# A change to a kernel

A Trainium2 kernel in raw Bass. Each change is traced through the code before it is run; then its result is given, and at the end why.

## The inputs

From the reference program:

~~~python
kernel_name = 'mk_early_fusion_d2_tok_img512_r4_bf597b'
~~~

The reference program's inputs, by name, type and shape:

~~~text
x: float32 [16, 3, 196, 196]
txt: float32 [16, 128, 128]
L0_tok_W: float32 [128, 588]
L0_tok_b: float32 [128]
L0_tok_token: float32 [1, 128]
L0_tok_pos: float32 [197, 128]
L0_attn_Wq: float32 [128, 128]
L0_attn_Wk: float32 [128, 128]
L0_attn_Wv: float32 [128, 128]
L0_attn_W1: float32 [16, 256]
L0_attn_b1: float32 [16]
L0_attn_W2: float32 [1, 16]
L0_attn_b2: float32 [1]
L0_ffn_router_w: float32 [128, 8]
L0_ffn_router_b: float32 [8]
L0_ffn_W1: float32 [8, 128, 512]
L0_ffn_b1: float32 [8, 512]
L0_ffn_W2: float32 [8, 512, 128]
L0_ffn_b2: float32 [8, 128]
L1_attn_mask: bool [512, 512]
L1_attn_padding_mask: bool [4, 512]
L1_attn_wq: float32 [128, 128]
L1_attn_bq: float32 [128]
L1_attn_wk: float32 [128, 128]
L1_attn_bk: float32 [128]
L1_attn_wv: float32 [128, 128]
L1_attn_bv: float32 [128]
L1_attn_wg: float32 [128, 128]
L1_attn_bg: float32 [128]
L1_attn_wo: float32 [128, 128]
L1_attn_bo: float32 [128]
L1_attn_fc1_w: float32 [512, 128]
L1_attn_fc1_b: float32 [512]
L1_attn_fc2_w: float32 [128, 512]
L1_attn_fc2_b: float32 [128]
L1_attn_ln_ffn_g: float32 [512]
L1_attn_ln_ffn_b: float32 [512]
L1_attn_n0_g: float32 [128]
L1_attn_n0_b: float32 [128]
L1_attn_n1_g: float32 [128]
L1_attn_n1_b: float32 [128]
L1_ffn_gate_w: float32 [16, 128]
L1_ffn_expert_bias: float32 [16]
L1_ffn_shared_gate_up: float32 [256, 128]
L1_ffn_shared_down: float32 [128, 128]
L1_ffn_expert_gate_up: float32 [16, 256, 128]
L1_ffn_expert_down: float32 [16, 128, 128]
~~~

## The kernel

This version passes the check below. Parts that the changes do not touch are left out, as marked.

~~~python
import math
from contextlib import ExitStack
import numpy as np
import concourse.bass as bass
from concourse import mybir
FP32 = mybir.dt.float32
FP32R = mybir.dt.float32r
U32 = mybir.dt.uint32
ALU = mybir.AluOpType
ACT = mybir.ActivationFunctionType
AX = mybir.AxisListType
B = 16
D = 128
N_PATCH, S_IMG, S_TXT = 14, 197, 128
S = S_IMG + S_TXT
P = 128
NC = (S + P - 1) // P
SP = NC * P
LAST = S - (NC - 1) * P
S2 = S + S % 2
ROWS = [P] * (NC - 1) + [LAST]
KT, KR = 5, 118
E0, F0 = 8, 512
FC = F0 // P
E1, F1 = 16, 128
NH, HD = 8, 16
# ... lines 27 to 29 left out
FF = 512
# ... lines 31 to 35 left out
    def __init__(self, sem, per, start=0):
        self.sem, self.per, self.start = sem, per, start
    def at(self, b, k):
        return b * self.per + k + self.start
def need(eng, sig, b, k, alone=None):
    v = sig.at(b, k)
    if not (isinstance(v, int) and v <= 0):
        eng.wait_ge(sig.sem, v)
        if alone is not None:
            eng.sem_inc(alone.sem, 1)
# ... lines 46 to 55 left out
def program(nc, t, out, stop=None):
    ctx = ExitStack()
    with ctx:
        def sb(name, shape, dt=FP32):
            return ctx.enter_context(nc.sbuf_tensor(name, shape, dt))
        def signal(name, per=1, start=0):
            return Signal(ctx.enter_context(nc.semaphore(name)), per, start)
        h_all = sb("h_all", [P, B * SP])
        OW = D + NH
        v_all = sb("v_all", [P, B * SP])
        src_d = nc.dram_tensor("src_d", (B, P, SP), FP32, kind="Internal").ap()
        g_d = nc.dram_tensor("g_d", (B, P, SP), FP32, kind="Internal").ap()
        o_d = nc.dram_tensor("o_d", (B, P, NC * OW), FP32, kind="Internal").ap()
        src_saved, g_saved, o_saved = signal("src_saved", 16), signal("g_saved", 16), signal("o_saved", 16)
        ident = sb("ident", [P, P])
# ... lines 71 to 101 stand in the diff
        base_in, tok_row_in, consts, ident_step = (signal(n) for n in ("base_in", "tok_row_in", "consts", "ident_step"))
        consts_v, setup_v, setup_pe = signal("consts_v"), signal("setup_v"), signal("setup_pe")
# ... lines 104 to 111 left out
        def token_stats(x, st, mv, link):
            nc.vector.sem_inc(waited.sem, 1)
# ... lines 114 to 116 left out
            nc.vector.sem_inc(waited.sem, 1)
# ... lines 118 to 120 left out
        with ExitStack() as l0:
            def sb0(name, shape, dt=FP32):
                return l0.enter_context(nc.sbuf_tensor(name, shape, dt))
            b1 = sb0("b1", [P, E0 * FC])
            b2 = sb0("b2", [E0, D])
            rw = sb0("rw", [P, E0])
            rb = sb0("rb", [P, E0])
# ... lines 128 to 137 left out
            bkvg = sb0("bkvg", [P, 3 * D])
            wq1 = sb0("wq1", [P, D])
            bq1 = sb0("bq1", [P, 1])
            bd = sb0("bd", [P, D])
# ... lines 142 to 148 stand in the diff
            kv_st = sb0("kv_st", [P, OW]); ksum = sb0("ksum", [P, 1])
            patch = sb0("patch", [KR, KT, S_IMG])
            xf = sb0("xf", [P, SP]); xfT = sb0("xfT", [P, SP])
            st_f = sb0("st_f", [P, NC, 6]); mv_f = sb0("mv_f", [P, NC, 2]); ve_f = sb0("ve_f", [P, NC]); rs_f = sb0("rs_f", [P, NC])
            qT = sb0("qT", [P, SP]); qTs = sb0("qTs", [P, SP]); kT = sb0("kT", [P, S])
            v_sb = sb0("v_sb", [P, NC, D])
# ... lines 155 to 161 stand in the diff
            top = sb0("top", [P, NC, 8]); tidx = sb0("tidx", [P, NC, 8], U32); tidf = sb0("tidf", [P, NC, 2])
            wsum = sb0("wsum", [P, NC]); winv = sb0("winv", [P, NC]); wt = sb0("wt", [P, NC, 2])
            eq = sb0("eq", [P, 2, NC, E0]); cp = sb0("cp", [P, 2, NC, E0])
            sc_ps, h_ps, y_ps, r_ps = banks[2:4], banks[4:6], banks[6], banks[7]
            misc_full, misc_free = signal("misc_full", 5), signal("misc_free", 5)
# ... lines 167 to 172 left out
            nmax_ok, exp_ok = signal("nmax_ok"), signal("exp_ok")
            lg_ok, ex_ok, comb_ok, in_ok = signal("lg_ok"), signal("ex_ok"), signal("comb_ok"), signal("in_ok")
            hid_full, hid_ok = signal("hid_full", E0 * FC), signal("hid_ok", E0 * FC, 2)
            y_full, y_free = signal("y_full", E0, 2), signal("y_free", E0, 1)
            a_chain, f_chain, m_chain = signal("a_chain", 3), signal("f_chain", 2), signal("m_chain", 12)
            l0_done = signal("l0_done")
            r_chain, rvar_ok, rrstd_ok = signal("r_chain", 3), signal("rvar_ok"), signal("rrstd_ok")
# ... lines 180 to 185 stand in the diff
            block = l0.enter_context(nc.Block())
            @block.sync
            def _(sp):
# ... lines 189 to 192 left out
                sp.dma_start(base_add[:, 0, :], t["L0_tok_b"].partition_broadcast(P)).then_inc(base_in.sem, 16)
                sp.dma_start(base_add[:, 1, :], t["L0_tok_b"].partition_broadcast(P)).then_inc(w_tok.sem, 16)
                sp.wait_ge(base_in.sem, 16)
                sp.dma_start(base_add[0:1, 0, :], t["L0_tok_token"]).then_inc(w_tok.sem, 16)
                sp.wait_ge(consts_v.sem, 1)
# ... lines 198 to 201 left out
                for dst, src in ((w1q[:], t["w1q"]), (w1k[:], t["w1k"]), (hb1[:], t["b1a"]), (w2s[:], t["w2a"])):
                    sp.dma_start(dst, src).then_inc(w_att.sem, 16)
# ... lines 204 to 228 stand in the diff
            def _(pool):
                nc.gpsimd.memset(neghalf[:], -0.5).then_inc(consts.sem, 1)
                nc.gpsimd.memset(ident[:], 0.0).then_inc(ident_step.sem, 1)
                nc.gpsimd.iota(iota[:], pattern=[[1, 16]], base=0, channel_multiplier=0, allow_small_or_imprecise_dtypes=True)
                pool.wait_ge(ident_step.sem, 1)
                nc.gpsimd.affine_select(out=ident[:], in_=ident[:], compare_op=ALU.not_equal, fill=1.0, base=0,
                                        pattern=[[-1, P]], channel_multiplier=1).then_inc(consts.sem, 1)
                def step(att, front, ret):
# ... lines 237 to 250 left out
                    if ret is not None:
                        nc.gpsimd.tensor_copy(v_all[:, bass.ds(ret * SP, SP)].rearrange("p (c d) -> p c d", c=NC), v_st[:, :, 0:D])\
# ... lines 253 to 258 left out
                pool.sem_inc(parts_free.sem, parts_free.start)
# ... lines 260 to 270 left out
            def _(pe):
# ... lines 272 to 293 left out
                def front(b, slot):
                    if slot == (5, 0) and not (isinstance(b, int) and b == 0):
                        tokens(b)
                    if slot == (6, 0):
                        need(pe, xf_ok, b, 1)
                        m = claim_f(b, 1)
                        for c in range(NC):
                            last = nc.tensor.transpose(m[:, c * P:(c + 1) * P], xf[:, c * D:(c + 1) * D], ident[:])
# ... lines 302 to 334 left out
                def attend(b, slot):
                    if slot in SLOTS:
                        score_groups(b, *SLOTS[slot])
                    if slot == (6, 0):
                        need(pe, exp_ok, b, 1)
# ... lines 340 to 346 stand in the diff
                        m = claim(b, 3)
                        for qc in range(NC):
                            for kc in range(NC):
                                last = nc.tensor.matmul(m[:, qc * D:(qc + 1) * D], pT[0:ROWS[kc], kc, qc * P:(qc + 1) * P],
                                                        v_sb[0:ROWS[kc], kc, :], start=(kc == 0), stop=(kc == NC - 1))
                        last.then_inc(misc_full.sem, 1)
                    if slot == (7, 1):
                        need(pe, xn_ok, b, 1)
                        m = claim(b, 4)
                        for c in range(NC):
                            last = nc.tensor.transpose(m[:, c * P:(c + 1) * P], xn[:, c * D:(c + 1) * D], ident[:])
                        last.then_inc(misc_full.sem, 1)
                def router(b):
                    need(pe, in_ok, b, 1)
                    for c in range(NC):
                        last = nc.tensor.matmul(misc[1][:, c * E0:(c + 1) * E0], xTm[:, c * P:(c + 1) * P], rw[:], start=True, stop=True)
                    last.then_inc(m_full.sem, 1)
                def up(b, e, half):
                    if e == 0:
# ... lines 366 to 373 stand in the diff
                    for c in range(NC):
                        for f in range(FC):
                            last = nc.tensor.matmul(y_ps[:, c * D:(c + 1) * D], hid[:, e % 2, f, c * P:(c + 1) * P], w2[:, e, f, :],
                                                    start=(f == 0), stop=(f == FC - 1))
                    last.then_inc(y_full.sem, 1)
                def biases(b, k):
                    if k == 0:
                        need(pe, comb_ok, b, 1)
                        for c in range(NC):
                            last = nc.tensor.transpose(misc[0][0:E0, c * P:(c + 1) * P], combm[:, c, 0:E0], ident[:])
                        last.then_inc(m_full.sem, 1)
                    if k == 1:
                        need(pe, m_free, b, 2)
                        for c in range(NC):
                            last = nc.tensor.matmul(misc[1][:, c * D:(c + 1) * D], combT[:, c * P:(c + 1) * P], b2[:], start=True, stop=True)
                        last.then_inc(m_full.sem, 1)
                def retain(b, slot):
                    if slot == (1, 1):
                        need(pe, src_ok, b, 1)
                        need(pe, r_free, b, 0)
                        for c in range(NC):
                            last = nc.tensor.transpose(r_ps[:, c * P:(c + 1) * P], src_st[:, c * D:(c + 1) * D], ident[:])
# ... lines 396 to 400 left out
                    if slot == (5, 1):
                        need(pe, r_free, b, 4)
                        nc.tensor.matmul(r_ps[:, 0:S], wq1[:], srcT[:, 0:S], start=True, stop=True)
                        for c in range(NC):
                            last = nc.tensor.matmul(r_ps[:, S:S + D + 1], k_st[0:ROWS[c], c, :], v_st[0:ROWS[c], c, :],
# ... lines 406 to 412 left out
                def step(moe, att, fro, ret):
                    for e in range(E0):
# ... lines 415 to 429 left out
                    if moe is not None:
                        down(moe, E0 - 1)
                pe.sem_inc(y_full.sem, y_full.start)
# ... lines 433 to 435 left out
                pe.wait_ge(w_att.sem, 16 * 8)
                pe.wait_ge(consts_v.sem, 2)
# ... lines 438 to 444 stand in the diff
                step(B - 2, B - 1, None, B - 3)
                step(B - 1, None, None, B - 2)
# ... lines 447 to 449 left out
            def _(act):
                def attend(b, slot):
                    n = 2 * slot[0] + slot[1] + 1
                    for g in range(*SLOTS.get((n // 2, n % 2), (0, 0))):
# ... lines 454 to 459 left out
                        nc.scalar.activation(th[:, g % NTH, :], hk[:], ACT.Tanh, bias=hq[:, g:g + 1]).then_inc(tanh_ok.sem, 1)
                    if slot == (5, 0):
# ... lines 462 to 468 stand in the diff
                    nc.scalar.activation(ex[:], lg[:], ACT.Exp).then_inc(ex_ok.sem, 1)
                def gelu(b, e, half):
                    need(act, y_full, b, e - 1)
                    for f in (2 * half, 2 * half + 1):
                        need(act, hid_full, b, FC * e + f + 1)
                        nc.scalar.activation(hid[:, e % 2, f, 0:S], h_ps[f % 2][:, 0:S], ACT.Gelu, bias=b1[:, e * FC + f:e * FC + f + 1])\
                            .then_inc(hid_ok.sem, 1)
                def step(moe, att):
                    for e in range(E0):
# ... lines 478 to 483 left out
                                attend(att, (e, k))
                act.sem_inc(hid_ok.sem, hid_ok.start)
# ... lines 486 to 491 stand in the diff
                step(B - 1, None)
            @block.vector
            def _(dve):
                dve.sem_inc(y_free.sem, y_free.start)
                nc.vector.memset(h_all[64:P, :].rearrange("p (b c d) -> p b c d", b=B, c=NC)[:, :, NC - 1, :], 0.0).then_inc(consts_v.sem, 1)
                nc.vector.memset(ones[:], 1.0)
                nc.vector.memset(qT[:, S:SP], 0.0)
                nc.vector.memset(qTs[:, S:SP], 0.0)
# ... lines 500 to 506 stand in the diff
                    .then_inc(consts_v.sem, 1)
                dve.wait_ge(consts_v.sem, 3)
                dve.wait_ge(txt_in.sem, 32)
                dve.wait_ge(consts.sem, 2)
                def attend(b, slot, link):
# ... lines 512 to 518 stand in the diff
                        need(dve, sc_free, b, NC)
                        nc.vector.tensor_scalar(nmax[:], smax[:], -1.0, None, ALU.mult).then_inc(nmax_ok.sem, 1)
                    if slot == (6, 0):
                        for kc in range(NC):
                            need(dve, misc_full, b, kc + 1)
                            nc.vector.tensor_copy(pT[0:ROWS[kc], kc, :], misc[kc % 2][0:ROWS[kc], 0:SP]).then_inc(misc_free.sem, 1)
                    if slot == (6, 1):
                        need(dve, exp_ok, b, 1)
                        link(nc.vector.reciprocal(rinv[:], rsum[:]))
                        need(dve, misc_full, b, 4)
                        for c in range(NC):
                            last = nc.vector.scalar_tensor_tensor(h1(b, c), misc[1][:, c * D:(c + 1) * D], rinv[:, c:c + 1], h1(b, c), ALU.mult, ALU.add)
# ... lines 531 to 534 left out
                    if slot == (7, 0):
                        need(dve, rstd_ok, b, 1)
                        for c in range(NC):
                            last = nc.vector.tensor_scalar(xn[:, c * D:(c + 1) * D], h1(b, c), mv[:, c, 0:1], rs[:, c:c + 1],
                                                           ALU.subtract, ALU.mult)
                        last.then_inc(xn_ok.sem, 1)
# ... lines 541 to 549 stand in the diff
                        m = sc_ps[1]
                        nc.vector.tensor_tensor(h1(b, 0), m[:, 0:D], base[:, 0, :], ALU.add)
                        rows = S_IMG - P
# ... lines 553 to 557 left out
                    if slot == (5, 1):
                        need(dve, frstd_ok, b, 1)
                        for c in range(NC):
                            last = nc.vector.tensor_scalar(xf[:, c * D:(c + 1) * D], h1(b, c), mv_f[:, c, 0:1], rs_f[:, c:c + 1],
                                                           ALU.subtract, ALU.mult)
# ... lines 563 to 566 left out
                    if slot == (6, 1):
# ... lines 568 to 571 left out
                        nc.vector.tensor_scalar(qTs[:, 0:S], sc_ps[1][:, 0:S], SCALE, None, ALU.mult).then_inc(f_free.sem, 1)
# ... lines 573 to 577 left out
                    if slot == (7, 1):
# ... lines 579 to 583 left out
                        dve.sem_inc(hbias_ok.sem, 1)
                def bc(x, n):
                    return x.unsqueeze(2).broadcast_to([P, NC, n])
                def logits(b, link):
                    need(dve, m_full, b, 1)
                    m3 = misc[1][:, 0:NC * E0].rearrange("p (c e) -> p c e", c=NC)
# ... lines 590 to 593 left out
                    nc.vector.tensor_tensor(lg[:], lg[:], bc(lmax[:], E0), ALU.subtract).then_inc(lg_ok.sem, 1)
                def route(b, link):
# ... lines 596 to 599 left out
                    dve.sem_inc(waited.sem, 1)
# ... lines 601 to 603 left out
                    dve.sem_inc(waited.sem, 1)
# ... lines 605 to 620 left out
                    nc.vector.tensor_tensor(combm[:, :, 0:E0], cp[:, 0], cp[:, 1], ALU.add).then_inc(comb_ok.sem, 1)
                def biases(b, k):
                    need(dve, m_full, b, 2 + k)
                    if k == 0:
                        nc.vector.tensor_copy(combT[:], misc[0][0:E0, 0:SP]).then_inc(m_free.sem, 1)
# ... lines 626 to 639 left out
                def retain(b, slot, rlink):
                    if slot == (0, 0):
                        need(dve, y_free, b, E0, waited)
# ... lines 643 to 654 left out
                    for c in range(NC):
                        if slot == (c + 3, 0):
# ... lines 657 to 661 left out
                            nc.vector.tensor_tensor(g_st[:, c, :], r_ps[:, 2 * D:3 * D], bkvg[:, 2 * D:], ALU.add).then_inc(r_free.sem, 1)
                            if c == NC - 1:
                                need(dve, r_free, b, 4)
                                dve.sem_inc(kvg_ok.sem, 1)
                    if slot == (6, 0):
# ... lines 667 to 669 left out
                        nc.vector.tensor_tensor(kv_st[:, 0:D], r_ps[:, S:S + D], bd[:], ALU.mult)
                        nc.vector.tensor_scalar(kv_st[:, D:], bd8[:], ksum[:], None, ALU.mult).then_inc(r_free.sem, 1)
                    if slot == (7, 0):
# ... lines 673 to 676 left out
                        dve.sem_inc(o_ok.sem, 1)
                def step(moe, att, fro, ret):
                    link, flink, mlink, rlink = Chain(dve, a_chain, att), Chain(dve, f_chain, fro), Chain(dve, m_chain, moe), Chain(dve, r_chain, ret)
                    for e in range(E0):
# ... lines 681 to 696 left out
                    if moe is not None:
                        add_expert(moe, E0 - 1)
# ... lines 699 to 702 left out
                        flink.end(f_chain.per)
                    if ret is not None:
# ... lines 705 to 710 stand in the diff
                step(B - 2, B - 1, None, B - 3)
                step(B - 1, None, None, B - 2)
                step(None, None, None, B - 1)
                dve.wait_ge(y_free.sem, y_free.at(B, 0))
                dve.wait_ge(w_moe.sem, 16 * 4)
        if stop == "l0":
            fin = signal("fin")
            with nc.Block() as block:
                @block.sync
                def _(sp):
                    for b in range(B):
                        for c in range(NC):
                            sp.dma_start(out[b, c * P:c * P + ROWS[c], :], h_all[0:ROWS[c], b * SP + c * P:b * SP + (c + 1) * P]).then_inc(fin.sem, 16)
                    sp.wait_ge(fin.sem, 16 * B * NC)
            return
# ... lines 726 to 731 stand in the diff
            wdn = sb1("wdn", [P, E1 + 1, D])
            lnb_w = sb1("lnb_w", [P, FC, P])
            o_in = sb1("o_in", [P, NC * OW]); g_in = sb1("g_in", [P, SP]); src_in = sb1("src_in", [P, SP])
            qk_sum = sb1("qk_sum", [P, NC, NH]); qk_abs = sb1("qk_abs", [P, NC, NH]); den = sb1("den", [P, NC, NH]); rden = sb1("rden", [P, NC, NH])
            og = sb1("og", [P, NC, NH, HD]); sq = sb1("sq", [P, NC, NH, HD])
            gsum = sb1("gsum", [P, NC, NH]); gmean = sb1("gmean", [P, NC, NH]); gss = sb1("gss", [P, NC, NH])
            gve = sb1("gve", [P, NC, NH]); grs = sb1("grs", [P, NC, NH])
            sg = sb1("sg", [P, SP]); oT = sb1("oT", [P, SP])
            x_pre = sb1("x_pre", [P, NC, D]); x1 = sb1("x1", [P, NC, D]); x1c = sb1("x1c", [P, NC, D]); x1T = sb1("x1T", [P, S])
            ff = sb1("ff", [P, FC, SP]); ffsq = sb1("ffsq", [P, FC, SP])
            fmean = sb1("fmean", [P, NC]); fms = sb1("fms", [P, NC]); fm2 = sb1("fm2", [P, NC]); fvar = sb1("fvar", [P, NC])
            fve = sb1("fve", [P, NC]); frs = sb1("frs", [P, NC]); fnm = sb1("fnm", [P, NC])
            x2 = sb1("x2", [P, NC, D]); x3 = sb1("x3", [P, NC, D])
            aff = sb1("aff", [P, NC, E1]); rscore = sb1("rscore", [P, NC, E1])
            top3 = sb1("top3", [P, NC, 8]); idx3 = sb1("idx3", [P, NC, 8], U32); idf3 = sb1("idf3", [P, NC, 3])
            eq3 = sb1("eq3", [P, 3, NC, E1]); sel = sb1("sel", [P, NC, E1])
            asum = sb1("asum", [P, NC]); ainv = sb1("ainv", [P, NC])
            ast = sb1("ast", [P, NC, 6]); amv = sb1("amv", [P, NC, 2]); ave = sb1("ave", [P, NC]); ars = sb1("ars", [P, NC])
# ... lines 750 to 755 stand in the diff
            og_ctr, sq_ok, gve_ok, grs_ok, silu_ok, og_ok = (signal(n) for n in ("og_ctr", "sq_ok", "gve_ok", "grs_ok", "silu_ok", "og_ok"))
            oT_full, oT_ok, wo_full, wo_read = (signal(n) for n in ("oT_full", "oT_ok", "wo_full", "wo_read"))
            avar_ok, arstd_ok, xpre_ok, x1g, x1_ok = (signal(n) for n in ("avar_ok", "arstd_ok", "xpre_ok", "x1g", "x1_ok"))
            x1T_full, x1T_ok, fc1_full = signal("x1T_full"), signal("x1T_ok"), signal("fc1_full", FC)
            ff_ok, ffsq_ok = signal("ff_ok", FC), signal("ffsq_ok")
# ... lines 761 to 768 left out
            gu_full, gate_ok = signal("gu_full", E1 + 1, 0), signal("gate_ok", E1 + 1, 2)
            hid1_ok = signal("hid1_ok", E1 + 1, 2)
            z_full, z_free = signal("z_full", E1 + 1, 2), signal("z_free", E1 + 1, 2)
            out_ok = signal("out_ok", 16)
            gu_ps, z_ps = banks[2:6], banks[6:8]
            NE = E1 + 1
# ... lines 775 to 778 left out
            def _(sp):
# ... lines 780 to 786 left out
                def store(b):
                    need(sp, z_free, b, NE)
# ... lines 789 to 794 stand in the diff
                load(1)
                load(2)
# ... lines 797 to 804 left out
            def _(pool):
# ... lines 806 to 808 left out
                def gain(b, x, y, g_, b_, sig_in, sig_mid, sig_out):
                    need(pool, sig_in, b, 1)
                    nc.gpsimd.tensor_tensor(y[:], x[:], g_[:].unsqueeze(1).broadcast_to([P, NC, D]), ALU.mult).then_inc(sig_mid.sem, 1)
                    need(pool, sig_mid, b, 1)
                    nc.gpsimd.tensor_tensor(y[:], y[:], b_[:].unsqueeze(1).broadcast_to([P, NC, D]), ALU.add).then_inc(sig_out.sem, 1)
                def step(two, one, zero):
                    if two is not None:
                        root(cve, crs, cvar_ok, crstd_ok, two, 1)
                        root(cve, crs, cvar_ok, crstd_ok, two, 2)
                        gain(two, x2, x3, n1g, n1b, x2_ok, x3g, x3_ok)
# ... lines 819 to 823 left out
                    if two is not None:
                        root(cve, crs, cvar_ok, crstd_ok, two, 3)
                    if one is not None:
                        gain(one, x_pre, x1, n0g, n0b, xpre_ok, x1g, x1_ok)
                        need(pool, x1_ok, one, 1)
                        nc.gpsimd.tensor_tensor(x1c[:], x1[:], c2[:].unsqueeze(1).broadcast_to([P, NC, D]), ALU.add).then_inc(x1c_ok.sem, 1)
# ... lines 830 to 840 left out
            def _(pe):
                pe.sem_inc(z_full.sem, z_full.start)
# ... lines 843 to 853 left out
                pe.wait_ge(head_free.sem, NH * NC)
                pe.wait_ge(setup_v.sem, 1)
# ... lines 856 to 859 left out
                nc.tensor.matmul(banks[7][:, 0:D], ones[0:1, :], fc2b[:], start=False, stop=True).then_inc(setup_pe.sem, 1)
# ... lines 861 to 879 left out
                def feed_forward(b, k):
# ... lines 881 to 883 left out
                    for f in (2 * k, 2 * k + 1):
                        if k:
                            need(pe, ff_ok, b, f - 1)
                        nc.tensor.matmul(banks[f % 2][:, 0:S], fc1[:, f * P:(f + 1) * P], x1T[:], start=True, stop=True).then_inc(fc1_full.sem, 1)
# ... lines 888 to 955 left out
            def _(act):
                act.sem_inc(gate_ok.sem, gate_ok.start)
# ... lines 958 to 962 left out
                def first_part(b, slot):
# ... lines 964 to 969 left out
                    if slot == 3:
                        need(act, oT_full, b, 1)
                        nc.scalar.activation(oT[:], banks[0][:, 0:SP], ACT.Copy).then_inc(oT_ok.sem, 1)
                    if slot == 13:
                        need(act, x1T_full, b, 1)
                        nc.scalar.activation(x1T[:], banks[0][:, 0:S], ACT.Copy).then_inc(x1T_ok.sem, 1)
                    if slot == 14:
                        for f in range(FC):
                            need(act, fc1_full, b, f + 1)
                            nc.scalar.activation(ff[:, f, 0:S], banks[f % 2][:, 0:S], ACT.Gelu, bias=fc1b[:, f:f + 1]).then_inc(ff_ok.sem, 1)
                    if slot == 15:
                        need(act, ff_ok, b, FC)
                        nc.scalar.activation(ffsq[:, :, 0:S], ff[:, :, 0:S], ACT.Square).then_inc(ffsq_ok.sem, 1)
                def second_part(b, slot):
                    if slot == 7:
                        normalise(b, x2, crs, cnm, cnm_ok, x2_ok)
                    if slot == 12:
                        need(act, xT_full, b, 1)
                        need(act, lin_ok, b, 0)
                        nc.scalar.activation(xT[:], banks[1][:, 0:SP], ACT.Copy).then_inc(xT_ok.sem, 1)
                    if slot == 14:
                        need(act, rt_full, b, 1)
                        nc.scalar.activation(aff[:], banks[1][:, 0:NC * E1].rearrange("p (c e) -> p c e", c=NC), ACT.Sigmoid).then_inc(aff_ok.sem, 1)
                        need(act, aff_ok, b, 1)
                        act.sem_inc(rt_read.sem, 1)
# ... lines 995 to 1012 left out
                nc.scalar.activation(wgu_hi[:], wgu[:], ACT.Copy).then_inc(whi_ok.sem, 1)
# ... lines 1014 to 1018 left out
                step(B - 1, None, None, None)
            @block.vector
# ... lines 1021 to 1034 stand in the diff
                        if ic == 0:
                            need(dve, head_full, h, NC)
# ... lines 1037 to 1042 stand in the diff
                dve.wait_ge(head_free.sem, NH * NC)
                dve.wait_ge(setup_v.sem, 2)
                def bc(x, n):
                    return x.unsqueeze(2).broadcast_to([P, NC, n])
                def per_head(x):
                    return x[:].rearrange("p c h -> p (c h)").unsqueeze(2).broadcast_to([P, NC * NH, HD])
                def flat(x):
                    return x[:].rearrange("p c h d -> p (c h) d")
                def normalise(x, y, mean, rstd):
                    for c in range(NC):
                        last = nc.vector.tensor_scalar(y[c], x[c], mean[:, c, 0:1], rstd[:, c:c + 1], ALU.subtract, ALU.mult)
                    return last
                def group_norm(b, slot, link):
                    if slot == 12:
                        need(dve, o_here, b, 16)
                        o3 = o_in[:].rearrange("p (c n) -> p c n", c=NC)
                        link(nc.vector.tensor_tensor(qk_sum[:], o3[:, :, D:], dsum[:], ALU.add))
                        link(nc.vector.scalar_tensor_tensor(qk_abs[:], qk_sum[:], -1.0, qk_sum[:], ALU.mult, ALU.max))
# ... lines 1061 to 1067 left out
                        link(nc.vector.tensor_tensor(flat(og), flat(og), per_head(rden), ALU.mult))
                    if slot == 13:
                        link(nc.vector.tensor_reduce(gsum[:].rearrange("p c h -> p (c h)"), flat(og), AX.X, ALU.add))
                        link(nc.vector.tensor_scalar(gmean[:], gsum[:], 1.0 / HD, None, ALU.mult))
                        nc.vector.tensor_tensor(flat(og), flat(og), per_head(gmean), ALU.subtract).then_inc(og_ctr.sem, 1)
                    if slot == 16:
                        need(dve, sq_ok, b, 1)
                        link(nc.vector.tensor_reduce(gss[:].rearrange("p c h -> p (c h)"), flat(sq), AX.X, ALU.add))
                        nc.vector.tensor_scalar(gve[:], gss[:], 1.0 / HD, 1e-6, ALU.mult, ALU.add).then_inc(gve_ok.sem, 1)
                def first_part(b, slot, link):
                    xs = [x_pre[:, c, :] for c in range(NC)]
                    og_flat = og[:].rearrange("p c h d -> p (c h d)")
                    if slot == 1:
# ... lines 1081 to 1083 left out
                        nc.vector.tensor_tensor(og_flat, og_flat, sg[:], ALU.mult).then_inc(og_ok.sem, 1)
                        need(dve, og_ok, b, 1)
                        dve.sem_inc(g_used.sem, 1)
                    if slot == 7:
# ... lines 1088 to 1091 left out
                        dve.sem_inc(src_used.sem, 1)
                        token_stats(xs, ast, amv, link)
                        nc.vector.tensor_scalar(ave[:], amv[:, :, 1], EPS, None, ALU.add).then_inc(avar_ok.sem, 1)
                    if slot == 8:
                        need(dve, arstd_ok, b, 1)
                        nc.vector.scalar_tensor_tensor(anm[:], amv[:, :, 0], -1.0, ars[:], ALU.mult, ALU.mult).then_inc(anm_ok.sem, 1)
                def second_part(b, slot, link):
# ... lines 1099 to 1101 left out
                    if slot == 3:
# ... lines 1103 to 1107 left out
                        nc.vector.tensor_scalar(cve[:], fvar[:], 0.0, 1e-6, ALU.max, ALU.add).then_inc(cvar_ok.sem, 1)
# ... lines 1109 to 1119 left out
                    if slot == 5:
                        need(dve, fc2_read, b, 1, waited)
                        token_stats(xs, cst, cmv, link)
                        nc.vector.tensor_scalar(cve[:], cmv[:, :, 1], EPS, None, ALU.add).then_inc(cvar_ok.sem, 1)
                    if slot == 6:
                        need(dve, crstd_ok, b, 2)
                        nc.vector.scalar_tensor_tensor(cnm[:], cmv[:, :, 0], -1.0, crs[:], ALU.mult, ALU.mult).then_inc(cnm_ok.sem, 1)
                    if slot == 9:
                        need(dve, hx_ok, b, 1, waited)
                        token_stats(hs, cst, cmv, link)
                        nc.vector.tensor_scalar(cve[:], cmv[:, :, 1], EPS, None, ALU.add).then_inc(cvar_ok.sem, 1)
                    if slot == 10:
                        need(dve, crstd_ok, b, 3)
                        normalise(hs, [xn[:, c * D:(c + 1) * D] for c in range(NC)], cmv, crs).then_inc(xn4_ok.sem, 1)
                def weights(b, slot, link):
                    if slot == 0:
                        need(dve, aff_ok, b, 1)
                        link(nc.vector.tensor_tensor(rscore[:], aff[:], eb[:].unsqueeze(1).broadcast_to([P, NC, E1]), ALU.add))
                        dve.sem_inc(waited.sem, 1)
# ... lines 1139 to 1141 left out
                    if slot == 1:
                        dve.sem_inc(waited.sem, 1)
# ... lines 1144 to 1175 left out
                def step(last, moe, two, one, zero):
                    alink, blink, hlink, glink = (Chain(dve, a_link, one), Chain(dve, b_link, two), Chain(dve, h_link, moe),
                                                  Chain(dve, g_link, zero))
                    for e in range(NE):
# ... lines 1180 to 1183 left out
                        if e == NE - 1 and two is not None:
                            need(dve, xT_ok, two, 1)
                            blink(nc.vector.tensor_copy(x_hi[:], xT[:]))
                            nc.vector.tensor_tensor(x_lo[:], xT[:], x_hi[:].bitcast(FP32), ALU.subtract).then_inc(lin_ok.sem, 1)
# ... lines 1188 to 1211 left out
                nc.vector.tensor_tensor(wgu_lo[:], wgu[:], wgu_hi[:].bitcast(FP32), ALU.subtract).then_inc(wlo_ok.sem, 1)
# ... lines 1213 to 1285 left out
~~~

## The check

Each version is built for the chip and then run in the instruction-level simulator with its race detector on. The run must end, and the outputs must be finite and agree with the reference within bounds. A version can fail by a data race, a semaphore race, a deadlock, NaN or inf, wrong values, a read of memory that it has not written, or a refusal by the build. The simulator fills memory that was never written with NaN and refuses most reads of bytes that still belong to an earlier tile. The race detector takes semaphore waits and drains, with what follows from them, as order. Queue order serves between TensorE's matmuls and transposes, except in the row-tile case below; on another engine it does not order a compute instruction's write after an earlier compute instruction's read, whatever the distance. It also counts as data races, when nothing orders them, two engines on one PSUM bank and 32-partition quadrant, reads included; two matmuls from different row tiles of one tiling mode into one bank and quadrant; and two Pool instructions in which different Q7 cores both read or both write the same 16 partitions, the cores being counted from each operand's start partition. A wait on an engine's compute instruction covers its earlier compute instructions. Most reads of SBUF or PSUM bytes last written under another tensor's name are refused, padding included.

## Change 1, to the kernel above

~~~diff
--- before.py
+++ after.py
@@ -71,31 +71,14 @@
         ones = sb("ones", [P, P])
         neghalf = sb("neghalf", [P, 24])
         iota = sb("iota", [P, 16])
-        w_moe0 = sb("w_moe0", [P, E0 * F0 + E0 * FC * D])
-        w1 = w_moe0[:, 0:E0 * F0].rearrange("p (e f) -> p e f", e=E0)
-        w2 = w_moe0[:, E0 * F0:].rearrange("p (e c d) -> p e c d", e=E0, c=FC)
+        w_moe0 = sb("w_moe0", [P, 2 * E0 * F0])
+        w2 = w_moe0[:, 0:E0 * F0].rearrange("p (e c d) -> p e c d", e=E0, c=FC)
+        w1_in = w_moe0[:, E0 * F0:].rearrange("p (e f) -> p e f", e=E0)
+        hid = w_moe0[:, E0 * F0:E0 * F0 + 2 * FC * SP].rearrange("p (k f n) -> p k f n", k=2, f=FC)
         decay = w_moe0[:, 0:NH * NC * S].rearrange("p (h c i) -> p h c i", h=NH, c=NC)
-        dsum = sb("dsum", [P, NC, NH])
-        wo = sb("wo", [P, D])
-        bo = sb("bo", [1, D])
-        fc1 = sb("fc1", [P, FF])
-        fc1b = sb("fc1b", [P, FC])
-        fc2 = sb("fc2", [P, FC, D])
-        fc2g = sb("fc2g", [P, FC, D + 1])
-        fc2b = sb("fc2b", [1, D])
-        lng = sb("lng", [P, FC])
-        lnb = sb("lnb", [P, FC])
-        c1 = sb("c1", [P, D])
-        c2 = sb("c2", [P, D])
-        n0g = sb("n0g", [P, D]); n0b = sb("n0b", [P, D])
-        n1g = sb("n1g", [P, D]); n1b = sb("n1b", [P, D])
-        gw = sb("gw", [P, E1])
-        eb = sb("eb", [P, E1])
         xn = sb("xn", [P, SP])
-        xT = sb("xT", [P, SP])
         st = sb("st", [P, NC, 6]); mv = sb("mv", [P, NC, 2]); ve = sb("ve", [P, NC]); rs = sb("rs", [P, NC])
         combm = sb("combm", [P, NC, E1])
-        cst = sb("cst", [P, NC, 6]); cmv = sb("cmv", [P, NC, 2]); cve = sb("cve", [P, NC]); crs = sb("crs", [P, NC])
         banks = [ctx.enter_context(nc.psum_tensor(f"bank{i}", [P, 512], FP32)) for i in range(8)]
         misc = banks[0:2]
         w_tok, w_att, w_moe, w_l1, txt_in, dec_in = (signal(n) for n in ("w_tok", "w_att", "w_moe", "w_l1", "txt_in", "dec_in"))
@@ -142,7 +125,8 @@
             bd8 = sb0("bd8", [P, NH])
             xTm = sb0("xTm", [P, SP])
             combT = sb0("combT", [E0, SP])
-            hid = sb0("hid", [P, 2, FC, SP])
+            w1_hi, w1_lo = sb0("w1_hi", [P, E0, F0], FP32R), sb0("w1_lo", [P, E0, F0], FP32R)
+            xm_hi, xm_lo = sb0("xm_hi", [P, SP], FP32R), sb0("xm_lo", [P, SP], FP32R)
             src_st = sb0("src_st", [P, SP]); srcT = sb0("srcT", [P, SP])
             k_st = sb0("k_st", [P, NC, D]); v_st = sb0("v_st", [P, NC, D + 1])
             g_st = sb0("g_st", [P, NC, D]); qrT = sb0("qrT", [P, SP])
@@ -155,7 +139,7 @@
             hk = sb0("hk", [P, S]); hq = sb0("hq", [P, NG])
             th = sb0("th", [P, NTH, S])
             sc = sb0("sc", [P, NC, S]); smax = sb0("smax", [P, NC]); nmax = sb0("nmax", [P, NC])
-            pr = sb0("pr", [P, NC, S]); rsum = sb0("rsum", [P, NC]); rinv = sb0("rinv", [P, NC])
+            rsum = sb0("rsum", [P, NC]); rinv = sb0("rinv", [P, NC])
             pT = sb0("pT", [P, NC, SP])
             lg = sb0("lg", [P, NC, E0]); lmax = sb0("lmax", [P, NC]); ex = sb0("ex", [P, NC, E0])
             esum = sb0("esum", [P, NC]); einv = sb0("einv", [P, NC]); prob = sb0("prob", [P, NC, E0])
@@ -180,6 +164,7 @@
             src_ok, v_saved, o_ok = signal("src_ok"), signal("v_saved"), signal("o_ok")
             parts_free = signal("parts_free", 1, 1)
             o_st = sb0("o_st", [P, NC * OW])
+            w1hi_ok, w1split, w1lo_ok = signal("w1hi_ok"), signal("w1split"), signal("w1lo_ok")
             r_full, r_free = signal("r_full", 6), signal("r_free", 6, 1)
             kvg_ok = signal("kvg_ok")
             st_r = sb0("st_r", [P, NC, 6]); mv_r = sb0("mv_r", [P, NC, 2]); ve_r = sb0("ve_r", [P, NC]); rs_r = sb0("rs_r", [P, NC])
@@ -204,25 +189,19 @@
                 sp.dma_start(b2a[:], t["L0_attn_b2"].partition_broadcast(P)).then_inc(w_att.sem, 16)
                 sp.dma_start(rw[:], t["L0_ffn_router_w"]).then_inc(w_att.sem, 16)
                 sp.dma_start(rb[:], t["L0_ffn_router_b"].partition_broadcast(P)).then_inc(w_att.sem, 16)
-                sp.dma_start(w1, t["w1e"]).then_inc(w_moe.sem, 16)
+                sp.dma_start(w1_in, t["w1e"]).then_inc(w_moe.sem, 16)
                 sp.dma_start(b1[:], t["b1e"]).then_inc(w_moe.sem, 16)
                 sp.dma_start(w2, t["w2e"]).then_inc(w_moe.sem, 16)
                 sp.dma_start(b2[:], t["L0_ffn_b2"]).then_inc(w_moe.sem, 16)
                 for dst, src in ((wkvg[:], t["wkvg"]), (wq1[:], t["wq1"]), (bq1[:], t["bq1"]), (bd[:], t["bd"]), (bd8[:], t["bd8"]),
-                                 (dsum[:], t["dsum"]), (wo[:], t["wo"]), (bo[:], t["bo"]), (fc1[:], t["fc1"]), (fc1b[:], t["fc1b"]),
-                                 (fc2[:], t["fc2"]), (fc2b[:], t["fc2b"]), (lng[:], t["lng"]), (lnb[:], t["lnb"]),
                                  (bkvg[:, 0:D], t["L1_attn_bk"].partition_broadcast(P)),
                                  (bkvg[:, D:2 * D], t["L1_attn_bv"].partition_broadcast(P)),
-                                 (bkvg[:, 2 * D:], t["L1_attn_bg"].partition_broadcast(P)),
-                                 (n0g[:], t["L1_attn_n0_g"].partition_broadcast(P)), (n0b[:], t["L1_attn_n0_b"].partition_broadcast(P)),
-                                 (n1g[:], t["L1_attn_n1_g"].partition_broadcast(P)), (n1b[:], t["L1_attn_n1_b"].partition_broadcast(P)),
-                                 (gw[:], t["gw"]), (eb[:], t["L1_ffn_expert_bias"].partition_broadcast(P)),
-                                 ):
+                                 (bkvg[:, 2 * D:], t["L1_attn_bg"].partition_broadcast(P))):
                     sp.dma_start(dst, src).then_inc(w_l1.sem, 16)
                 with sp.Fori(1, B) as b:
                     sp.wait_ge(patch_used.sem, b)
                     sp.dma_start(patch[:], t["patches"][bass.ds(b, 1)].rearrange("b k c s -> k (b c) s")).then_inc(patch_in.sem, 16)
-                sp.wait_ge(w_l1.sem, 16 * 23)
+                sp.wait_ge(w_l1.sem, 16 * 8)
                 sp.wait_ge(l0_done.sem, 1)
                 sp.dma_start(decay, t["decay"]).then_inc(dec_in.sem, 16)
             @block.gpsimd
@@ -340,7 +319,7 @@
                         for kc in range(NC):
                             m = claim(b, kc)
                             for qc in range(NC):
-                                last = nc.tensor.transpose(m[0:ROWS[kc], qc * P:(qc + 1) * P], pr[:, qc, kc * P:kc * P + ROWS[kc]], ident[:])
+                                last = nc.tensor.transpose(m[0:ROWS[kc], qc * P:(qc + 1) * P], sc[:, qc, kc * P:kc * P + ROWS[kc]], ident[:])
                             last.then_inc(misc_full.sem, 1)
                     if slot == (6, 1):
                         need(pe, misc_free, b, 3)
@@ -366,8 +345,9 @@
                         need(pe, in_ok, b, 1)
                     for f in (2 * half, 2 * half + 1):
                         need(pe, hid_ok, b, FC * e + f - 1)
-                        nc.tensor.matmul(h_ps[f % 2][:, 0:S], w1[:, e, f * P:(f + 1) * P], xTm[:, 0:S], start=True, stop=True)\
-                            .then_inc(hid_full.sem, 1)
+                        for n, (w, x) in enumerate(((w1_hi, xm_hi), (w1_hi, xm_lo), (w1_lo, xm_hi))):
+                            last = nc.tensor.matmul(h_ps[f % 2][:, 0:S2], w[:, e, f * P:(f + 1) * P], x[:, 0:S2], start=(n == 0), stop=(n == 2))
+                        last.then_inc(hid_full.sem, 1)
                 def down(b, e):
                     need(pe, hid_ok, b, FC * (e + 1))
                     need(pe, y_free, b, e)
@@ -438,7 +418,8 @@
                 step(None, None, 0, None)
                 step(None, 0, 1, None)
                 pe.wait_ge(w_moe.sem, 16 * 4)
-                pe.wait_ge(w_l1.sem, 16 * 23)
+                pe.wait_ge(w1lo_ok.sem, 1)
+                pe.wait_ge(w_l1.sem, 16 * 8)
                 step(0, 1, 2, None)
                 with pe.Fori(0, B - 3) as b:
                     step(b + 1, b + 2, b + 3, b)
@@ -462,7 +443,8 @@
                         need(act, nmax_ok, b, 1)
                         need(act, misc_free, b, 0)
                         for c in range(NC):
-                            last = nc.scalar.activation(pr[:, c, :], sc[:, c, :], ACT.Exp, bias=nmax[:, c:c + 1], accum_out=rsum[:, c:c + 1])
+                            last = nc.scalar.activation(sc[:, c, :], sc[:, c, :], ACT.Exp, bias=nmax[:, c:c + 1],
+                                                        accum_out=rsum[:, c:c + 1])
                         last.then_inc(exp_ok.sem, 1)
                 def route(b):
                     need(act, lg_ok, b, 1)
@@ -486,6 +468,8 @@
                 act.wait_ge(consts_v.sem, 2)
                 step(None, 0)
                 act.wait_ge(w_moe.sem, 16 * 4)
+                nc.scalar.activation(w1_hi[:], w1_in, ACT.Copy).then_inc(w1hi_ok.sem, 1)
+                act.wait_ge(w1lo_ok.sem, 1)
                 step(0, 1)
                 with act.Fori(1, B - 1) as b:
                     step(b, b + 1)
@@ -500,7 +484,7 @@
                 nc.vector.memset(qrT[:, S:SP], 0.0)
                 nc.vector.memset(v_st[:], 1.0)
                 dve.sem_inc(r_free.sem, r_free.start)
-                nc.vector.memset(hid[:, :, :, S:], 0.0).then_inc(consts_v.sem, 1)
+                dve.sem_inc(consts_v.sem, 1)
                 dve.wait_ge(w_tok.sem, 16 * 5)
                 nc.vector.tensor_tensor(base[:, 0, :], base[:, 0, :], base_add[:, 0, :], ALU.add)
                 nc.vector.tensor_tensor(base[0:S_IMG - P, 1, :], base[0:S_IMG - P, 1, :], base_add[0:S_IMG - P, 1, :], ALU.add)\
@@ -512,7 +496,7 @@
                     for c, at in ((0, (2, 1)), (1, (4, 0)), (2, (5, 0))):
                         if slot == at:
                             need(dve, est_ok, b, min(16 * (c + 1), NG))
-                            need(dve, exp_ok, b, 0)
+                            need(dve, misc_full, b, 0)
                             nc.vector.tensor_scalar(sc[:, c, :], sc_ps[c % 2][:, 0:S], b2a[:], None, ALU.add, ALU.max,
                                                     accum_out=smax[:, c:c + 1]).then_inc(sc_free.sem, 1)
                     if slot == (5, 0):
@@ -541,9 +525,10 @@
                     if slot == (7, 1):
                         need(dve, hid_full, b, 0)
                         need(dve, misc_full, b, 5)
+                        nc.vector.tensor_copy(xm_hi[:], misc[0][:, 0:SP])
                         nc.vector.tensor_copy(xTm[:], misc[0][:, 0:SP]).then_inc(misc_free.sem, 1)
                         need(dve, misc_free, b, 5)
-                        dve.sem_inc(in_ok.sem, 1)
+                        nc.vector.tensor_tensor(xm_lo[:], xTm[:], xm_hi[:].bitcast(FP32), ALU.subtract).then_inc(in_ok.sem, 1)
                 def front(b, slot, link):
                     if slot == (5, 0):
                         need(dve, f_full, b, 1)
@@ -705,6 +690,10 @@
                         rlink.end(r_chain.per)
                 step(None, None, 0, None)
                 step(None, 0, 1, None)
+                dve.wait_ge(w1hi_ok.sem, 1)
+                nc.vector.tensor_tensor(w1_lo[:], w1_in, w1_hi[:].bitcast(FP32), ALU.subtract).then_inc(w1split.sem, 1)
+                dve.wait_ge(w1split.sem, 1)
+                nc.vector.memset(hid[:, :, :, S:], 0.0).then_inc(w1lo_ok.sem, 1)
                 step(0, 1, 2, None)
                 with dve.Fori(0, B - 3) as b:
                     step(b + 1, b + 2, b + 3, b)
@@ -726,6 +715,24 @@
         with ExitStack() as l1:
             def sb1(name, shape, dt=FP32):
                 return l1.enter_context(nc.sbuf_tensor(name, shape, dt))
+            dsum = sb1("dsum", [P, NC, NH])
+            wo = sb1("wo", [P, D])
+            bo = sb1("bo", [1, D])
+            fc1 = sb1("fc1", [P, FF])
+            fc1b = sb1("fc1b", [P, FC])
+            fc2 = sb1("fc2", [P, FC, D])
+            fc2g = sb1("fc2g", [P, FC, D + 1])
+            fc2b = sb1("fc2b", [1, D])
+            lng = sb1("lng", [P, FC])
+            lnb = sb1("lnb", [P, FC])
+            c1 = sb1("c1", [P, D])
+            c2 = sb1("c2", [P, D])
+            n0g = sb1("n0g", [P, D]); n0b = sb1("n0b", [P, D])
+            n1g = sb1("n1g", [P, D]); n1b = sb1("n1b", [P, D])
+            gw = sb1("gw", [P, E1])
+            eb = sb1("eb", [P, E1])
+            xT = sb1("xT", [P, SP])
+            cst = sb1("cst", [P, NC, 6]); cmv = sb1("cmv", [P, NC, 2]); cve = sb1("cve", [P, NC]); crs = sb1("crs", [P, NC])
             wgu = sb1("wgu", [P, E1 + 1, 2 * F1])
             wgu_hi, wgu_lo = sb1("wgu_hi", [P, E1 + 1, 2 * F1], FP32R), sb1("wgu_lo", [P, E1 + 1, 2 * F1], FP32R)
             x_hi, x_lo = sb1("x_hi", [P, SP], FP32R), sb1("x_lo", [P, SP], FP32R)
@@ -750,6 +757,7 @@
             anm = sb1("anm", [P, NC]); cnm = sb1("cnm", [P, NC])
             gate = sb1("gate", [P, 2, S]); hid1 = sb1("hid1", [P, 3, SP])
             head_full, head_free = signal("head_full", NC), signal("head_free", NC)
+            w_small = signal("w_small")
             whi_ok, wlo_ok = signal("whi_ok"), signal("wlo_ok")
             w_moe1, o_here, g_here, src_here = signal("w_moe1"), signal("o_here", 16), signal("g_here", 16), signal("src_here", 16)
             o_used, g_used, src_used = signal("o_used"), signal("g_used"), signal("src_used")
@@ -789,6 +797,12 @@
                     for c in range(NC):
                         dst = out[bass.ds(b, 1), c * P:c * P + ROWS[c], :].rearrange("a s d -> (a s) d")
                         sp.dma_start(dst, h_all[0:ROWS[c], bass.ds(b * SP + c * P, P)]).then_inc(out_ok.sem, 16)
+                for dst, src in ((fc2[:], t["fc2"]), (fc2b[:], t["fc2b"]), (lng[:], t["lng"]), (lnb[:], t["lnb"]), (dsum[:], t["dsum"]),
+                                 (wo[:], t["wo"]), (bo[:], t["bo"]), (fc1[:], t["fc1"]), (fc1b[:], t["fc1b"]),
+                                 (n0g[:], t["L1_attn_n0_g"].partition_broadcast(P)), (n0b[:], t["L1_attn_n0_b"].partition_broadcast(P)),
+                                 (n1g[:], t["L1_attn_n1_g"].partition_broadcast(P)), (n1b[:], t["L1_attn_n1_b"].partition_broadcast(P)),
+                                 (gw[:], t["gw"]), (eb[:], t["L1_ffn_expert_bias"].partition_broadcast(P))):
+                    sp.dma_start(dst, src).then_inc(w_small.sem, 16)
                 load(0)
                 sp.dma_start(wgu[:], t["wgu"]).then_inc(w_moe1.sem, 16)
                 sp.dma_start(wdn[:], t["wdn"]).then_inc(w_moe1.sem, 16)
@@ -1021,14 +1035,9 @@
             def _(dve):
                 dve.sem_inc(hid1_ok.sem, hid1_ok.start)
                 dve.sem_inc(z_free.sem, z_free.start)
-                dve.wait_ge(w_l1.sem, 16 * 23)
                 nc.vector.memset(hid1[:, :, S:], 0.0)
                 nc.vector.memset(ff[:, :, S:], 0.0)
                 nc.vector.memset(ffsq[:, :, S:], 0.0)
-                for f in range(FC):
-                    nc.vector.tensor_scalar(fc2g[:, f, 0:D], fc2[:, f, :], lng[:, f:f + 1], None, ALU.mult)
-                    nc.vector.tensor_scalar(lnb_w[:, f, :], ones[:], lnb[:, f:f + 1], None, ALU.mult)
-                nc.vector.memset(fc2g[:, :, D:], 1.0).then_inc(setup_v.sem, 1)
                 for h in range(NH):
                     for ic in range(NC):
                         need(dve, head_full, h, ic + 1)
@@ -1037,6 +1046,11 @@
                         dst = v_all[0:ROWS[ic], :].rearrange("p (b c d) -> p b c d", b=B, c=NC)[:, :, ic, h * HD:(h + 1) * HD]
                         nc.vector.tensor_copy(dst, banks[3 * (h % 2) + ic][0:ROWS[ic], 0:B * HD].rearrange("p (b d) -> p b d", b=B))\
                             .then_inc(head_free.sem, 1)
+                dve.wait_ge(w_small.sem, 16 * 15)
+                for f in range(FC):
+                    nc.vector.tensor_scalar(fc2g[:, f, 0:D], fc2[:, f, :], lng[:, f:f + 1], None, ALU.mult)
+                    nc.vector.tensor_scalar(lnb_w[:, f, :], ones[:], lnb[:, f:f + 1], None, ALU.mult)
+                nc.vector.memset(fc2g[:, :, D:], 1.0).then_inc(setup_v.sem, 1)
                 dve.wait_ge(setup_pe.sem, 1)
                 nc.vector.tensor_copy(c1[:], banks[6][:, 0:D])
                 nc.vector.tensor_copy(c2[:], banks[7][:, 0:D]).then_inc(setup_v.sem, 1)
~~~

### Trace

**Step 1. The diff in order.**
- Persistent SBUF: `w_moe0` becomes `[P, 2*E0*F0]`. `w2` takes its first half; `w1_in` and `hid` share the second; `decay` starts at 0. The layer-1 weights, `xT` and `cst`/`cmv`/`cve`/`crs` leave this scope.
- Layer-0 scope: old `hid` and `pr` go. `w1_hi`, `w1_lo`, `xm_hi`, `xm_lo` (FP32R) and signals `w1hi_ok`, `w1split`, `w1lo_ok` come.
- SP: `w1_in` loaded; 15 loads leave the `w_l1` list; its count goes from 23 to 8.
- PE: transposes read `sc`; `up` runs three FP32R matmuls of S2 columns; start-up waits change.
- ACT: Exp in place on `sc`; splits `w1_hi`; waits `w1lo_ok`.
- DVE: `hid` memset replaced by `dve.sem_inc(consts_v.sem, 1)`; the `sc` guard becomes `misc_full`; `xm_hi`/`xm_lo` made; `w1_lo` and the memset of `hid` added before step(0, 1, 2).
- Layer 1: the tensors return as `sb1`; 15 loads on `w_small`; the `fc2g`/`lnb_w` set-up moves after the head loop.

**Step 2. Layout of w_moe0.** Its size is 2·8·512 = 8192 floats. `w2` is 8·4·128 = 4096, at 0 to 4095. `w1_in` is 4096 to 8191. `hid` is 2·4·384 = 3072, at 4096 to 7167. `decay` is 8·3·325 = 7800, which fits. All are views of one tensor, so the foreign-name rule is not touched.

**Step 3. Can hid overwrite w1_in too early?** ACT waits `w_moe` at 64, covering all four loads, then writes `w1_hi` and raises `w1hi_ok`. DVE waits that, writes `w1_lo` and raises `w1split`, waits `w1split`, and memsets columns 325 to 383 of each `hid` row, raising `w1lo_ok`. The first Gelu is in ACT's `step(0, 1)`, after `act.wait_ge(w1lo_ok.sem, 1)`. ACT's read precedes the memset through `w1hi_ok`, and DVE's own read through `w1split`. PE's first `up` and `down` follow `pe.wait_ge(w1lo_ok.sem, 1)`, so both split tensors and the zero padding are there.

**Step 4. Does the new handshake close a cycle?** ACT reaches the split after `step(None, 0)`. DVE reaches its wait after `step(None, 0, 1, None)`, whose ACT partner is attention of batch 0, already issued by ACT. PE has issued `step(None, 0, 1, None)` before its wait. SP issues the `w_moe` loads before its patch loop. The bodies of the step functions are partly left out, but no printed line makes those first steps wait on ACT's `step(0, 1)`.

**Step 5. decay over hid.** SP waits `l0_done` before loading `decay`. Its increment stands in left-out lines. The former owner of this range was also read by PE at the end of layer 0, and the Gelu writes of `hid` precede PE's `down` through `hid_ok` at FC(e+1). If `l0_done` follows the last `down`, those writes are covered; the line itself is not printed.

**Step 6. sc in place of pr.** DVE writes `sc` for batch b after `misc_full` at 5b. For b = 1 that is 5: three probability transposes, the product with V and the `xn` transpose of batch 0. The transposes read `sc` and waited `exp_ok`, so ACT's in-place Exp and its read of `nmax` are covered too. For b = 15 the value is 75, by the same argument. ACT's Exp waits `nmax_ok`, raised by a DVE instruction after the three `sc` writes. `smax` is rewritten on DVE after its own earlier read: that read raised `nmax_ok`, which ACT took before `exp_ok`, hence before `misc_full`. Widths are S on both sides.

**Step 7. xm_hi and xm_lo.** At (7, 1) DVE waits `hid_full` at 32b, so all of batch b-1's 32 `up` groups have finished reading. It waits `misc_full` 5, copies `misc[0]` to `xm_hi`, then to `xTm` with the fifth `misc_free`. It waits that, which covers both copies, and the subtract raises `in_ok`. PE's router and `up` wait `in_ok`. DVE's next write of `xm_hi` after its own subtract's read is ordered through `in_ok`, PE and `hid_full`. The moving operand ends at S2 = 326; column 325 is written because the copy covers 384. The output of 326 floats fits a 2 KiB bank, and Gelu reads 325. Layer 1 already makes FP32R pairs through the same ACT and DVE instructions. Three products drop only lo·lo.

**Step 8. The bare consts_v increment.** Before, the `hid` memset carried the second increment on completion. Now `dve.sem_inc(consts_v.sem, 1)` follows six memsets with no wait on them. The Trainium skill's page on PSUM says a sequencer-only increment waits for dispatch, not completion. The question is whether SP's `wait_ge(consts_v.sem, 1)`, meant for the `h_all` memset, can be met by it. On that reading yes: text rows reach partitions 64 to 68 of chunk 2, which the memset zeroes, if the left-out loads of lines 198 to 201 are the text. The kernel elsewhere waits its own signal before such an increment, as `need(dve, misc_free, b, 5)` did before `dve.sem_inc(in_ok.sem, 1)`. Against that, the check says that a wait on an engine's compute instruction covers its earlier compute instructions, and both increments are in DVE's own queue, the memset first. If `sem_inc` counts as such an instruction, value 1 is the memset's and value 2 covers all six. This place stays open, with the check's stated rule leaning towards order.

**Step 9. Do the other memsets depend on it?** `qT`, `qTs`, `qrT` padding and `v_st` are on DVE before the instructions that fill the same tensors, and the printed PE consumers follow later DVE signals. `ones` is seen read only in layer 1. Only `h_all` is exposed.

**Step 10. Counts.** `w_l1`: five in the first part plus three biases gives 8, and both waits say 16·8. `w_small`: 4 + 5 + 4 + 2 = 15, and DVE waits 16·15. DVE's removed `w_l1` wait guarded only the moved tensors.

**Step 11. Who guards the moved layer-1 weights?** Only DVE waits `w_small`, then raises `setup_v`. PE waits `setup_v` 1 before `fc2b` and, in printed order, before `fc1`. ACT's `fc1b` follows `fc1_full`. Pool's `n0g` follows `xpre_ok`, and `n1g` follows `x2_ok`, both behind DVE statistics issued after that wait. `dsum` and `eb` are read on DVE later still.

**Step 12. Set-up after the heads.** PE waits `head_free` at 24 and then `setup_v` at 1. DVE raises `setup_v` after its 24 evacuations without needing `setup_pe` first, so no cycle arises. PE's head loop is left out, but its printed `setup_v` wait stands after `head_free`.

**Step 13. Space.** Layer 0 gains about 35 KiB and loses about 28 KiB of `hid`, `pr` and moved weights. The total cannot be formed, as NTH and several tensors are not printed.

**Step 14. Weighing.** The overlay, the in-place softmax and the moved weights close on printed waits. The riskiest new access is Gelu's write of `hid` over `w1_in`, closed by `act.wait_ge(w1lo_ok.sem, 1)`. The one live doubt is Step 8: if the detector takes a bare increment as unordered with the memset before it, a semaphore race on `consts_v` would be met first. A pass is the likelier forecast, by a modest margin.

Verdict before the run: it passes the check (chance of passing: 60 in 100).

### Result

The version failed with a semaphore race.

~~~text
SemaphoreRace: SP (I-61) waits for semaphore $113 consts_v >= 1, which can be met by DVE (I-2864) (incremented it to 1) and also by DVE (I-2871) (incremented it to 2): on hardware the wait may pass after either.
~~~

## Trying a fix

Step 8 names the fault: I-2864 is the `h_all` memset, and I-2871, seven instructions later, is the bare `dve.sem_inc(consts_v.sem, 1)`, unordered with that memset's completion. The second increment must ride on a DVE memset's completion; `v_st`, the last one, covers all six.

~~~diff
--- before.py
+++ after.py
@@ -483,7 +483,6 @@
                 nc.vector.memset(qTs[:, S:SP], 0.0)
                 nc.vector.memset(qrT[:, S:SP], 0.0)
-                nc.vector.memset(v_st[:], 1.0)
+                nc.vector.memset(v_st[:], 1.0).then_inc(consts_v.sem, 1)
                 dve.sem_inc(r_free.sem, r_free.start)
-                dve.sem_inc(consts_v.sem, 1)
                 dve.wait_ge(w_tok.sem, 16 * 5)
                 nc.vector.tensor_tensor(base[:, 0, :], base[:, 0, :], base_add[:, 0, :], ALU.add)
~~~

Both increments now belong to DVE memsets, as in the passing kernel, so value 1 is the `h_all` memset's and value 2 covers all six. The count before the wait for 3 stays three. The patch adds no wait and no bytes. The race was met by an early SP wait, so the in-place softmax, the overlay or the moved weights could still hide a second fault; their printed waits close, which favours a pass. Chance of passing: 77 in 100.

The patched version passed the check.

The run confirms that the second increment on the `v_st` memset's completion ends the race, and no further fault showed; the patched version was not run on a chip. The patch cures the fault and gives up nothing. Its "must" is too strong: a wait on the `h_all` memset before the bare increment would also order the two. "Their printed waits close" overstates: the `l0_done` increment that guards `decay` is in left-out lines.

## Why change 1 failed

By the Trainium skill's page on PSUM, a bare increment waits only for dispatch, so it can come first and meet a wait meant for an earlier completion. Before, it rode on the `hid` memset, whose completion follows the `h_all` memset's in one FIFO engine. A chip would be exposed as well: SP could act before the zeros land. The transfer at risk is likely the text load, whose lines are left out; no run showed wrong data.

The trace in hindsight. Step 8 stopped at the right line, asked whether the bare increment could meet SP's wait on `consts_v`, and then leaned the other way. It set "a wait on an engine's compute instruction covers its earlier compute instructions" against the page on PSUM, and allowed that `sem_inc` could count as such an instruction because both increments stand in DVE's queue, "the memset first". That is issue order.

The printed code showed the safe form: `need(dve, misc_free, b, 5)` stood before `dve.sem_inc(in_ok.sem, 1)`, and `need(dve, r_free, b, 4)` stands before `dve.sem_inc(kvg_ok.sem, 1)`. The new line has no such wait on the memset.

The conditional's result, "value 2 covers all six", does not hold either, since its premise is false: with a bare increment, value 2 shows the `h_all` memset done, but not the five after it. The waits for 2 on PE and ACT therefore no longer covered the later memsets, and Step 9's "Only `h_all` is exposed" rested on the later DVE signals and on `ones` being read only in layer 1. Step 14 repeats the lean. The patched version makes value 2 cover all six again.

To carry over. When a change replaces an engine instruction's `.then_inc` by a bare `sem_inc`, check every wait on that semaphore: the bare increment can overtake an earlier increment that fires on completion, unless a wait or a drain before it orders it after that completion. It is also safe for a wait that it is ordered after.
